# A change to a kernel

A Trainium2 kernel in Tile for eight cores. Each change is traced through the code before it is run; then its result is given, and at the end why.

## The inputs

From the reference program:

~~~python
kernel_name = 'mk_recurrent_d1_jaxref_r4_b4a310'
~~~

The reference program's inputs, by name, type and shape, before any split over the cores:

~~~text
L0_attn_x: bfloat16 [8, 512, 512]
L0_attn_Wq: bfloat16 [512, 512]
L0_attn_Wk: bfloat16 [512, 512]
L0_attn_Wv: bfloat16 [512, 512]
L0_attn_Wo: bfloat16 [512, 512]
L0_ffn_w_fc: bfloat16 [2048, 512]
L0_ffn_w_proj: bfloat16 [512, 2048]
~~~

## The kernel

This version passes the check below.

~~~python
import math
import ml_dtypes
import numpy as np
from concourse import mybir
from concourse.libnrt import PhysicalAddress, get_dma_mask_from_physical, logical_to_physical_core_id
BF = mybir.dt.bfloat16
F32 = mybir.dt.float32
ALU = mybir.AluOpType
ACTF = mybir.ActivationFunctionType
AX = mybir.AxisListType
CORES = ("core_a", "core_b", "hbm")
def input_shard_spec():
    return {
        "L0_attn_x": (CORES, None, None),
        "L0_attn_Wv": (CORES, None),
        "L0_attn_Wo": (CORES, None),
        "L0_ffn_w_fc": (CORES, None),
        "L0_ffn_w_proj": (None, CORES),
    }
def _consts():
    p = np.arange(128)
    t = np.arange(512)
    j = (p % 32) // 2
    inv = np.exp(-math.log(10000.0) * (2.0 * j) / 32.0)
    ang = t[None, :] * inv[:, None]
    sign = np.where(p % 2 == 0, -1.0, 1.0)[:, None]
    table = np.concatenate([np.cos(ang), np.sin(ang) * sign], axis=1)
    return np.eye(128).astype(ml_dtypes.bfloat16), table.astype(ml_dtypes.bfloat16)
def kernel(tc, ins, outs):
    nc = tc.nc
    out = outs[0]
    S = 512
    ET = mybir.EngineType
    x_d = ins["L0_attn_x"][:, :, :].rearrange("b (t p) d -> p (b t) d", p=128)
    w_d = [ins["L0_attn_W" + n][:, :].rearrange("(o p) i -> p o i", p=128) for n in "qk"]
    fc_d = ins["L0_ffn_w_fc"][:, :].rearrange("(o p) i -> p o i", p=128)
    pj_d = ins["L0_ffn_w_proj"][:, :].rearrange("(o p) f -> p o f", p=128)
    id_np, table_np = _consts()
    id_d = nc.inline_tensor(id_np, name="identity")
    cst_d = nc.inline_tensor(table_np, name="rope_table")
    with (
        tc.sbuf_pool(name="big", bufs=1) as big,
        tc.sbuf_pool(name="work", bufs=2) as work,
        tc.sbuf_pool(name="pp", bufs=4) as pp,
        tc.psum_pool(name="ps_s", bufs=2) as ps_s,
        tc.psum_pool(name="ps_mm", bufs=1) as ps_mm,
        tc.psum_pool(name="ps_av", bufs=2) as ps_av,
    ):
        ident = big.tile([128, 128], BF, name="ident")
        x_sb = big.tile([128, 4, S], BF, name="x_sb")
        w_sb = [big.tile([128, 4, 512], BF, name="w_sb%d" % i) for i in range(2)]
        vo_sb = big.tile([128, 512], BF, name="vo_sb")
        allVO = big.tile([128, 8, 4, 128], BF, name="allVO")
        fc_sb = big.tile([128, 2, 512], BF, name="fc_sb")
        pj_sb = big.tile([128, 4, 256], BF, name="pj_sb")
        cst = big.tile([128, 1024], BF, name="cst")
        cos = cst[:, 0:512]
        sin = cst[:, 512:1024]
        counts = big.tile([128, 8], F32, name="counts")
        part_all = big.tile([128, 8, 2], F32, name="part_all")
        allF = big.tile([128, 8, 1024], BF, name="allF")
        allP = big.tile([128, 8, 1028], BF, name="allP")
        ev = [big.tile([128, 8, 512], BF, name="ev%d" % i) for i in range(3)]
        evh = [big.tile([128, 8, 256], BF, name="evh%d" % i) for i in range(2)]
        nc.scalar.preload_act_table_set("gelu_and_others")
        nc.sync.dma_start(out=ident[:], in_=id_d[:, :])
        for tt in range(4):
            nc.sync.dma_start(out=x_sb[:, tt, :], in_=x_d[:, tt, :])
        nc.sync.dma_start(out=w_sb[0][:], in_=w_d[0])
        nc.sync.dma_start(out=fc_sb[:], in_=fc_d)
        nc.sync.dma_start(out=pj_sb[:], in_=pj_d)
        nc.sync.dma_start(out=vo_sb[0:64, :], in_=ins["L0_attn_Wv"][:, :])
        nc.sync.dma_start(out=vo_sb[64:128, :], in_=ins["L0_attn_Wo"][:, :])
        nc.sync.dma_start(out=w_sb[1][:], in_=w_d[1])
        nc.sync.dma_start(out=cst[:], in_=cst_d[:, :])
        for e in evh:
            nc.vector.memset(e[:], 0.0)
        zero = big.tile([128, 128], BF, name="zero")
        nc.gpsimd.memset(zero[:], 0.0)
        mhalf = big.tile([128, 4], F32, name="mhalf")
        nc.gpsimd.memset(mhalf[:], -0.5)
        ones_f = big.tile([128, 128], F32, name="ones_f")
        nc.gpsimd.memset(ones_f[:], 1.0)
        ones_b = big.tile([128, 128], BF, name="ones_b")
        nc.gpsimd.memset(ones_b[:], 1.0)
        v_sb = big.tile([128, 4, 16, 33], BF, name="v_sb")
        nc.gpsimd.memset(v_sb[:, :, :, 32:33], 1.0)
        with (
            tc.collective(
                replica_groups=[list(range(8))],
                shared_outs=[part_all[:], counts[:], allVO[:], allF[:], allP[:]] + [e[:] for e in ev + evh],
                sems=10,
            ) as cc,
            tc.manual_schedule(engines={ET.PE, ET.Activation, ET.DVE, ET.Pool}),
        ):
            sems = cc.sems
            def gather(k, dst, src):
                inc = cc.remote_dma_broadcast_einops(dst, src, remote_sem=sems[k], repeat="R p f -> S p R f")
                cc.wait_inc(sems[k], inc, acquire=[dst])
            stats = big.tile([128, 4, 6], F32, name="stats")
            mv = big.tile([128, 4, 2], F32, name="mv")
            ve2 = big.tile([128, 4], F32, name="ve2")
            rstd2 = big.tile([128, 4], F32, name="rstd2")
            ve1 = big.tile([128, 4], F32, name="ve1")
            rstd1 = big.tile([128, 4], F32, name="rstd1")
            cfac = big.tile([128, 4], F32, name="cfac")
            xf = big.tile([128, 4, S], BF, name="xf")
            xfT = big.tile([128, 4, S], BF, name="xfT")
            wTq = big.tile([128, 4, 512], BF, name="wTq")
            wTk = big.tile([128, 4, 512], BF, name="wTk")
            def ln_stats(tt):
                nc.vector.bn_stats(stats[:, tt, :], x_sb[:, tt, :])
            def ln_moments(tt):
                nc.vector.bn_aggr(mv[:, tt, :], stats[:, tt, :])
            def ln_scale(a, b):
                nc.vector.tensor_scalar(ve2[:, a:b], mv[:, a:b, 1], 1.0 + 1e-6, 1e-11, ALU.mult, ALU.add)
                nc.gpsimd.tensor_tensor(rstd2[:, a:b], ve2[:, a:b], mhalf[:, a:b], ALU.pow)
            def ln_apply(tt):
                nc.vector.tensor_scalar(xf[:, tt, :], x_sb[:, tt, :], mv[:, tt, 0:1], rstd2[:, tt : tt + 1], ALU.subtract, ALU.mult)
            def xf_transpose(tt):
                pt = ps_av.tile([128, 4, 128], BF, name="av")
                for ic in range(4):
                    nc.tensor.transpose(pt[:, ic, :], xf[:, tt, ic * 128 : (ic + 1) * 128], ident[:])
                return pt
            def w_transpose(src, half):
                pt = ps_mm.tile([128, 4, 256], BF, name="m%d" % half)
                for o in range(2):
                    for ic in range(4):
                        nc.tensor.transpose(pt[:, ic, o * 128 : (o + 1) * 128], src[:, half * 2 + o, ic * 128 : (ic + 1) * 128], ident[:])
                return pt
            def tok(tt):
                return slice(tt * 128, (tt + 1) * 128)
            def split(col, name):
                hi = big.tile([128, 4], BF, name=name + "_hi")
                lo = big.tile([128, 4], BF, name=name + "_lo")
                nc.vector.tensor_copy(hi[:], col[:])
                nc.vector.tensor_tensor(lo[:], col[:], hi[:], ALU.subtract)
                return hi, lo
            def row_broadcast(ps, parts):
                for k in range(4):
                    for j, part_k in enumerate(parts):
                        nc.tensor.matmul(ps[:, k * 128 : (k + 1) * 128], part_k[:, k : k + 1].to_broadcast([128, 128]), ident[:], start=j == 0, stop=j == 1)
            warm = ps_s.tile([128, 2, 512], F32, name="s")
            for _ in range(64):
                nc.tensor.matmul(warm[:, 0, 0:128], zero[:], zero[:], start=True, stop=True)
            ln_stats(0)
            ln_stats(1)
            ln_moments(0)
            ln_moments(1)
            ln_stats(2)
            ln_scale(0, 2)
            ln_stats(3)
            ln_moments(2)
            ln_moments(3)
            ln_scale(2, 4)
            ln_apply(0)
            ln_apply(1)
            ln_apply(2)
            ln_apply(3)
            nc.gpsimd.tensor_scalar(ve1[:], mv[:, :, 1], 1e-5, None, ALU.add)
            nc.gpsimd.tensor_tensor(rstd1[:], ve1[:], mhalf[:], ALU.pow)
            nc.gpsimd.tensor_tensor(cfac[:], ve2[:], rstd2[:], ALU.mult)
            nc.gpsimd.tensor_tensor(cfac[:], cfac[:], rstd1[:], ALU.mult)
            def rope_cos(raw):
                qc = work.tile([128, 2, 512], BF, name="qc")
                for k in range(2):
                    nc.gpsimd.tensor_tensor(qc[:, k, :], raw[:, k, :], cosc[:], ALU.mult)
                return qc
            swap = [i ^ 1 for i in range(32)]
            def rope_sin(w, c0, raw, qc):
                sh = pp.tile([128, 2, 512], BF, name="pe")
                nc.vector.stream_shuffle(sh[:].rearrange("p a b -> p (a b)").bitcast(F32), raw[:].rearrange("p a b -> p (a b)").bitcast(F32), swap)
                qs = pp.tile([128, 2, 512], BF, name="pe")
                for k in range(2):
                    nc.vector.tensor_tensor(qs[:, k, :], sh[:, k, :], sinc[:], ALU.mult)
                nc.vector.tensor_tensor(qkT[:, w, c0 : c0 + 2, :], qc[:], qs[:], ALU.add)
            tot = big.tile([128, 2], F32, name="tot")
            gam = big.tile([128, 2], F32, name="gam")
            thr = big.tile([128, 2], F32, name="thr")
            nthr = big.tile([128, 2], F32, name="nthr")
            mineF = big.tile([128, 1024], BF, name="mineF")
            mineP = big.tile([128, 1028], BF, name="mineP")
            def thresholds():
                nc.vector.tensor_reduce(tot[:], part_all[:].rearrange("p r f -> p f r"), AX.X, ALU.add)
                nc.vector.tensor_scalar(nthr[:], tot[:], -0.5 / 1048576.0, -0.5e-6, ALU.mult, ALU.add)
                nc.vector.tensor_scalar(thr[:], tot[:], 0.5 / 1048576.0, 0.5e-6, ALU.mult, ALU.add)
                nc.vector.tensor_scalar(gam[:], tot[:], 1.0 / 1048576.0, None, ALU.mult)
            def ternary(t, k):
                neg = work.tile([128, 1024], BF, name="scr")
                pos = work.tile([128, 1024], BF, name="scr")
                nc.vector.tensor_scalar(neg[:], fpT[:, k, :], nthr[:, k : k + 1], None, ALU.is_lt)
                nc.vector.tensor_scalar(pos[:], fpT[:, k, :], thr[:, k : k + 1], None, ALU.is_gt)
                nc.vector.tensor_tensor(t, pos[:], neg[:], ALU.subtract)
            def values_of(tt):
                ps = ps_mm.tile([128, 512], F32, name="m%d" % (tt % 2))
                for ic in range(4):
                    nc.tensor.matmul(ps[:], xfT[:, ic, tok(tt)], allVO[:, :, ic, 0:64], start=ic == 0, stop=ic == 3)
                nc.scalar.activation(v_sb[:, tt, :, 0:32], ps[:].rearrange("p (h d) -> p h d", h=16), ACTF.Copy, scale=cfac[:, tt : tt + 1])
            def qk(w, c0):
                ps = ps_s.tile([128, 2, 512], F32, name="s")
                wT = (wTq, wTk)[w]
                for k in range(2):
                    c = c0 + k
                    for ic in range(4):
                        nc.tensor.matmul(ps[:, k, :], wT[:, ic, c * 128 : (c + 1) * 128], xfT[:, ic, :], start=ic == 0, stop=ic == 3)
                    yield
                raw = work.tile([128, 2, 512], BF, name="raw", bufs=3)
                nc.scalar.copy(raw[:], ps[:])
                yield raw
            def run(gen):
                for raw in gen:
                    pass
                return raw
            qkT = big.tile([128, 2, 4, S], BF, name="qkT")
            part = big.tile([128, 2], F32, name="part")
            mineVO = big.tile([128, 512], BF, name="mineVO")
            partm = big.tile([128, 2], F32, name="partm")
            fpT = big.tile([128, 2, 1024], BF, name="fpT")
            cosc = big.tile([128, 512], BF, name="cosc")
            sinc = big.tile([128, 512], BF, name="sinc")
            wqa = w_transpose(w_sb[0], 0)
            xp = [xf_transpose(0)]
            nc.scalar.copy(xfT[:, :, tok(0)], xp[0][:])
            nc.scalar.copy(wTq[:, :, 0:256], wqa[:])
            for tt in (1, 2, 3):
                xp.append(xf_transpose(tt))
                nc.vector.tensor_copy(xfT[:, :, tok(tt)], xp[tt][:])
            vop = ps_av.tile([128, 4, 128], BF, name="av")
            for ic in range(4):
                nc.tensor.transpose(vop[:, ic, :], vo_sb[:, ic * 128 : (ic + 1) * 128], ident[:])
            nc.vector.tensor_reduce(part[:, 0:1], fc_sb[:].rearrange("p a b -> p (a b)"), AX.X, ALU.add, apply_absolute_value=True)
            scr = work.tile([128, 1024], BF, name="scr")
            nc.scalar.activation(scr[:], pj_sb[:].rearrange("p a b -> p (a b)"), ACTF.Abs, accum_out=part[:, 1:2])
            nc.scalar.copy(mineVO[:], vop[:].rearrange("p a b -> p (a b)"))
            q0 = qk(0, 0)
            next(q0)
            gp = ps_av.tile([128, 512], F32, name="av")
            nc.tensor.matmul(gp[:, 0:2], ones_f[:], part[:], start=True, stop=True)
            nc.vector.tensor_copy(partm[:], gp[:, 0:2])
            gather(0, part_all[:], partm[:])
            gather(7, allVO[:].rearrange("p r a b -> p r (a b)"), mineVO[:])
            raw_q0 = run(q0)
            cparts = split(cfac, "cfac")
            wqb = w_transpose(w_sb[0], 1)
            nc.vector.tensor_copy(wTq[:, :, 256:512], wqb[:])
            rawT = ps_s.tile([128, 2, 1024], BF, name="s")
            for fo in range(2):
                for ic in range(4):
                    nc.tensor.transpose(rawT[:, 0, ic * 256 + fo * 128 : ic * 256 + fo * 128 + 128], fc_sb[:, fo, ic * 128 : (ic + 1) * 128], ident[:])
            for fo in range(2):
                for oc in range(4):
                    nc.tensor.transpose(rawT[:, 1, fo * 512 + oc * 128 : fo * 512 + (oc + 1) * 128], pj_sb[:, oc, fo * 128 : (fo + 1) * 128], ident[:])
            nc.scalar.copy(fpT[:, 0, :], rawT[:, 0, :])
            nc.scalar.copy(fpT[:, 1, :], rawT[:, 1, :])
            cb = ps_av.tile([128, 512], F32, name="av")
            row_broadcast(cb, cparts)
            nc.vector.tensor_tensor(cosc[:], cb[:], cos, ALU.mult)
            nc.vector.tensor_tensor(sinc[:], cb[:], sin, ALU.mult)
            wka = w_transpose(w_sb[1], 0)
            nc.scalar.copy(wTk[:, :, 0:256], wka[:])
            raw_q1 = run(qk(0, 2))
            thresholds()
            ternary(mineF[:], 0)
            qc_q0 = rope_cos(raw_q0)
            gather(1, allF[:], mineF[:])
            wkb = w_transpose(w_sb[1], 1)
            nc.vector.tensor_copy(wTk[:, :, 256:512], wkb[:])
            raw_k0 = run(qk(1, 0))
            rope_sin(0, 0, raw_q0, qc_q0)
            qc_q1 = rope_cos(raw_q1)
            rope_sin(0, 2, raw_q1, qc_q1)
            raw_k1 = run(qk(1, 2))
            qc_k0 = rope_cos(raw_k0)
            for tt in range(4):
                values_of(tt)
            qc_k1 = rope_cos(raw_k1)
            rope_sin(1, 0, raw_k0, qc_k0)
            rope_sin(1, 2, raw_k1, qc_k1)
            ternary(mineP[:, 0:1024], 1)
            hT = big.tile([128, 16, S], BF, name="hT")
            sums = {}
            def up(r):
                ps = ps_s.tile([128, 2, 512], F32, name="s")
                for fo in range(2):
                    for ic in range(4):
                        o = ic * 256 + fo * 128
                        nc.tensor.matmul(ps[:, fo, :], allF[:, r, o : o + 128], xfT[:, ic, :], start=ic == 0, stop=ic == 3)
                h = hT[:, 2 * r : 2 * r + 2, :]
                nc.scalar.activation(h, ps[:], ACTF.Gelu, scale=gam[:, 0:1])
                h1 = work.tile([128, S], BF, name="h1")
                nc.gpsimd.tensor_tensor(h1[:], hT[:, 2 * r, :], hT[:, 2 * r + 1, :], ALU.add)
                sq = work.tile([128, 2, S], BF, name="sq")
                nc.vector.tensor_tensor(sq[:], h, h, ALU.mult)
                h2 = work.tile([128, S], BF, name="h2")
                nc.vector.tensor_tensor(h2[:], sq[:, 0, :], sq[:, 1, :], ALU.add)
                sums[r] = (h1, h2)
            def hidden_stats(r):
                for k, h in enumerate(sums.pop(r)):
                    for tt in range(4):
                        nc.tensor.matmul(st_ps[:, k, tt : tt + 1], h[:, tok(tt)], ones_b[:, 0:1], start=False, stop=r == 7, skip_group_check=True)
            rs = big.tile([128, 512], F32, name="rs")
            for r in range(8):
                up(r)
                if r == 1:
                    rc = ps_mm.tile([128, 4], F32, name="m0")
                    for oc in range(4):
                        for fo in range(2):
                            o = fo * 512 + oc * 128
                            nc.tensor.matmul(rc[:, oc : oc + 1], mineP[:, o : o + 128], ones_b[:, 0:1], start=fo == 0, stop=fo == 1)
                    nc.vector.tensor_copy(mineP[:, 1024:1028], rc[:])
                    gather(2, allP[:], mineP[:])
                    st_ps = ps_av.tile([128, 2, 4], F32, name="av")
                    nc.tensor.matmul(st_ps[:].rearrange("p a b -> p (a b)"), zero[:], zero[:, 0:8], start=True, stop=False, skip_group_check=True)
                if r >= 2:
                    hidden_stats(r - 2)
                if r == 5:
                    rcs = big.tile([128, 4], F32, name="rcs")
                    nc.vector.tensor_reduce(rcs[:], allP[:, :, 1024:1028].rearrange("p r f -> p f r"), AX.X, ALU.add)
                    rparts = split(rcs, "rcs")
                if r == 7:
                    rb = ps_mm.tile([128, 512], F32, name="m1")
                    row_broadcast(rb, rparts)
                    nc.vector.tensor_copy(rs[:], rb[:])
            nc.scalar.preload_act_table_set("exp_and_others")
            inv_sqrt = 1.0 / math.sqrt(32.0)
            group = {0: 4, 1: 2, 2: 1, 3: 1}
            units = [(qt, c0, group[qt]) for qt in range(4) for c0 in range(0, 4, group[qt])]
            rec_all = big.tile([128, 64], F32, name="rec_all")
            first = [sum(nh * 4 for _, _, nh in units[:u]) for u in range(len(units))]
            recs = [rec_all[:, k : k + nh * 4].rearrange("p (a b c) -> p a b c", b=4, c=1) for k, (_, _, nh) in zip(first, units)]
            pes = {}
            gates = {}
            ctxs = {}
            ctxTs = {}
            pos = {}
            nm = big.tile([128, 4], F32, name="nm")
            hs = big.tile([128, 4], F32, name="hs")
            def scores(u):
                qt, c0, nh = units[u]
                n = qt + 1
                ps = [ps_s.tile([128, 2, 512], F32, name="s") for _ in range(2)]
                for ci in range(nh):
                    for kc in range(n):
                        for j in range(4):
                            o = (ci * n + kc) * 128
                            nc.tensor.matmul(
                                ps[j // 2][:, j % 2, o : o + 128],
                                qkT[j * 32 : j * 32 + 32, 1, c0 + ci, tok(kc)],
                                qkT[j * 32 : j * 32 + 32, 0, c0 + ci, tok(qt)],
                                start=True,
                                stop=True,
                            )
                for half in range(2):
                    pe = pp.tile([128, 2, nh, n, 128], BF, name="pe")
                    nc.scalar.activation(
                        pe[:].rearrange("p b c k q -> p b (c k q)"), ps[half][:, :, 0 : nh * n * 128], ACTF.Exp, scale=inv_sqrt
                    )
                    nc.gpsimd.affine_select(
                        pe[:, :, :, qt, :], pe[:, :, :, qt, :],
                        pattern=[[0, 2], [0, nh], [1, 128]], compare_op=ALU.is_ge, fill=0.0, base=0, channel_multiplier=-1,
                    )
                    pes[u, half] = pe
            def values(u, part):
                qt, c0, nh = units[u]
                n = qt + 1
                nc2 = min(nh, 2)
                av = ps_av.tile([128, nc2, 4, 33], F32, name="av")
                for j in range(4):
                    pe = pes[u, j // 2]
                    for ci in range(nc2):
                        h = (c0 + part * 2 + ci) * 4 + j
                        for kc in range(n):
                            nc.tensor.matmul(av[:, ci, j, :], pe[:, j % 2, part * 2 + ci, kc, :], v_sb[:, kc, h, :], start=kc == 0, stop=kc == n - 1)
                ctx = work.tile([128, nc2, 4, 32], BF, name="ctx")
                rec = recs[u][:, part * 2 : part * 2 + nc2]
                nc.vector.reciprocal(rec, av[:, :, :, 32:33])
                nc.vector.tensor_tensor(ctx[:], av[:, :, :, 0:32], rec.to_broadcast([128, nc2, 4, 32]), ALU.mult)
                ctxs[u, part] = ctx
            def flip(u, part):
                nc2 = min(units[u][2], 2)
                ctx = ctxs.pop((u, part))
                ct = ps_av.tile([128, nc2, 128], BF, name="av")
                for ci in range(nc2):
                    nc.tensor.transpose(ct[:, ci, :], ctx[:, ci].rearrange("p a b -> p (a b)"), ident[:])
                ctxT = work.tile([128, nc2, 128], BF, name="ctxT", bufs=3)
                nc.vector.tensor_copy(ctxT[:], ct[:])
                ctxTs[u, part] = ctxT
            def wo(u, part):
                qt, c0, nh = units[u]
                nc2 = min(nh, 2)
                ctxT = ctxTs.pop((u, part))
                for ci in range(nc2):
                    c = c0 + part * 2 + ci
                    if c == 3:
                        settle(qt)
                    if c == 0:
                        pos[qt] = ps_mm.tile([128, 512], F32, name="m1")
                    po = pos[qt]
                    if qt == 3 and c == 3:
                        for k in range(2):
                            nc.tensor.matmul(po[:, k * 256 : k * 256 + 256], ctxT[:, ci, :], allVO[:, k * 4 : k * 4 + 4, c, 64:128], start=False, stop=True, skip_group_check=True)
                        finish_half(0)
                        finish_half(1)
                    else:
                        nc.tensor.matmul(po[:], ctxT[:, ci, :], allVO[:, :, c, 64:128], start=c == 0, stop=c == 3, skip_group_check=True)
                        if c == 3:
                            finish(qt)
            def gate(qt):
                th, hu = gates[qt]
                g = work.tile([128, 512], BF, name="g", bufs=4)
                nc.vector.scalar_tensor_tensor(g[:], th[:], 1.0, hu[:], ALU.add, ALU.mult)
                gates[qt] = g
            def finish(qt):
                sg = work.tile([128, 512], BF, name="sg")
                nc.vector.tensor_tensor(sg[:], pos[qt][:], gates[qt][:], ALU.mult)
                y = work.tile([128, 512], BF, name="y")
                nc.vector.tensor_tensor(y[:], sg[:], x_sb[:, qt, :], ALU.add)
                gather(3 + qt, ev[qt][:], y[:])
                nc.sync.dma_start(out=out[:, tok(qt), :].rearrange("r p d -> p r d"), in_=ev[qt][:])
            yh = {}
            def finish_half(k):
                cols = slice(k * 256, k * 256 + 256)
                sg = work.tile([128, 256], BF, name="sgh")
                nc.vector.tensor_tensor(sg[:], pos[3][:, cols], gates[3][:, cols], ALU.mult)
                yh[k] = work.tile([128, 256], BF, name="yh")
                nc.vector.tensor_tensor(yh[k][:], sg[:], x_sb[:, 3, cols], ALU.add)
            count = big.tile([128, 1], F32, name="count")
            good = big.tile([128, 1], mybir.dt.int32, name="good")
            def check_sums():
                inside = big.tile([128, 64], F32, name="inside")
                same = big.tile([128, 64], F32, name="same")
                nc.vector.tensor_scalar(inside[:], rec_all[:], 1e-25, 1e25, ALU.max, ALU.min)
                nc.vector.tensor_tensor(same[:], inside[:], rec_all[:], ALU.is_equal)
                nc.vector.tensor_reduce(count[:], same[:], AX.X, ALU.add)
                cp = ps_av.tile([128, 512], F32, name="av")
                nc.tensor.matmul(cp[:, 0:1], ones_f[:], count[:], start=True, stop=True)
                nc.vector.tensor_copy(count[:], cp[:, 0:1])
                gather(9, counts[:].rearrange("p (r f) -> p r f", f=1), count[:])
            def total_good():
                nc.vector.tensor_reduce(count[:], counts[:], AX.X, ALU.add)
                nc.vector.tensor_copy(good[:], count[:])
            def send_last():
                pair = (sems[6], sems[8])
                for arm in tc.SwitchCoreId([ET.Pool], n=512):
                    node, base = arm.pa.node_id, arm.logical - arm.logical % 8
                    cores = [logical_to_physical_core_id(base + r, node, trn_type="TRN2") for r in range(8)]
                    masks = [get_dma_mask_from_physical(c, cores[0]) for c in cores]
                    to, me = PhysicalAddress.from_phys(cores[0]), arm.logical % 8
                    for k in range(2):
                        cc.remote_dma(evh[k][:, me, :], yh[k][:], remote_sem=pair[k], pid=to.pnc, routing_id=to.rid, dma_engine_mask=masks[me])
                    if me == 0:
                        for k in range(2):
                            cc.wait_inc(pair[k], sum(bin(m).count("1") for m in masks), acquire=[evh[k][:]])
                for k in range(2):
                    nc.sync.dma_start(out=out[:, tok(3), k * 256 : k * 256 + 256].rearrange("r p d -> p r d"), in_=evh[k][:])
            def norm_mean():
                nc.vector.tensor_scalar(nm[:], st_ps[:, 0, :], -1.0 / 2048.0, None, ALU.mult)
            def norm_scale():
                hv = big.tile([128, 4], F32, name="hv")
                hq = big.tile([128, 4], F32, name="hq")
                nc.vector.tensor_scalar(hv[:], st_ps[:, 1, :], 1.0 / 2048.0, None, ALU.mult)
                nc.vector.tensor_tensor(hq[:], nm[:], nm[:], ALU.mult)
                nc.vector.tensor_tensor(hv[:], hv[:], hq[:], ALU.subtract)
                nc.vector.tensor_scalar(hv[:], hv[:], 0.0, 1e-6, ALU.max, ALU.add)
                nc.gpsimd.tensor_tensor(hs[:], hv[:], mhalf[:], ALU.pow)
            def down(qt):
                ps = ps_mm.tile([128, 512], F32, name="m0")
                for c in range(16):
                    nc.tensor.matmul(ps[:], hT[:, c, tok(qt)], allP[:, c // 2, (c % 2) * 512 : (c % 2) * 512 + 512], start=c == 0, stop=c == 15)
                    if c < 15:
                        yield
                u = work.tile([128, 512], F32, name="u")
                nc.vector.scalar_tensor_tensor(u[:], rs[:], nm[:, qt : qt + 1], ps[:], ALU.mult, ALU.add)
                if qt == 0:
                    nc.vector.tensor_scalar(hs[:], hs[:], gam[:, 1:2], 0.5, ALU.mult, ALU.mult)
                th = work.tile([128, 512], F32, name="th")
                nc.scalar.activation(th[:], u[:], ACTF.Tanh, scale=hs[:, qt : qt + 1])
                hu = work.tile([128, 512], BF, name="hu")
                nc.vector.tensor_scalar(hu[:], u[:], hs[:, qt : qt + 1], None, ALU.mult)
                gates[qt] = (th, hu)
                yield
            steps = [gen for qt in range(4) for gen in [down(qt)] * 16]
            progress = [0]
            owed = [0]
            def fill(k):
                k = min(k + owed[0], len(steps))
                owed[0] = 0
                for i in range(k):
                    next(steps.pop(0))
                    progress[0] += 1
                    if progress[0] % 16 == 0:
                        owed[0] = k - i - 1
                        return
            gated = [0]
            def gate_ready():
                while gated[0] < 4 and (progress[0] >= 16 * (gated[0] + 1) + 2 or not steps):
                    gate(gated[0])
                    gated[0] += 1
            hidden_stats(6)
            fill(5)
            scores(0)
            hidden_stats(7)
            norm_mean()
            norm_scale()
            fill(9)
            last = len(units) - 1
            ready = []
            def flip_ready():
                for it in ready:
                    flip(*it)
            def wo_ready():
                for it in ready:
                    wo(*it)
                ready.clear()
            def settle(qt):
                while progress[0] < 16 * (qt + 1):
                    fill(16 * (qt + 1) - progress[0])
                while gated[0] <= qt:
                    gate(gated[0])
                    gated[0] += 1
            for u, (qt, c0, nh) in enumerate(units):
                if u < last:
                    scores(u + 1)
                flip_ready()
                gate_ready()
                a, b = {0: (1, 2)}.get(u, (2, 3)) if u < last else (0, 0)
                fill(a)
                for part in range((nh + 1) // 2):
                    values(u, part)
                    if part == 0:
                        wo_ready()
                    fill(b)
                for part in range((nh + 1) // 2):
                    ready.append((u, part))
            flip_ready()
            gate_ready()
            check_sums()
            wo_ready()
            send_last()
            total_good()
            n_good = nc.values_load(good[0:1, 0:1], min_val=0, max_val=65536, skip_runtime_bounds_check_because="a count of 65536 comparisons")
        with tc.If(n_good < 65536):
            ys = [big.tile([128, 512], BF, name="ys%d" % qt) for qt in range(4)]
            def slow_tile(qt):
                n = qt + 1
                po = ps_mm.tile([128, 512], F32, name="m1")
                for c in range(4):
                    ctx = work.tile([128, 1, 4, 32], BF, name="ctx")
                    for j in range(4):
                        rows = slice(j * 32, j * 32 + 32)
                        ps = ps_s.tile([128, 2, 512], F32, name="s")
                        nc.tensor.matmul(ps[:, 0, 0 : n * 128], qkT[rows, 0, c, tok(qt)], qkT[rows, 1, c, 0 : n * 128], start=True, stop=True)
                        sc = work.tile([128, 512], F32, name="u")
                        nc.scalar.copy(sc[:, 0 : n * 128], ps[:, 0, 0 : n * 128])
                        nc.gpsimd.affine_select(
                            sc[:, tok(qt)], sc[:, tok(qt)],
                            pattern=[[-1, 128]], compare_op=ALU.is_ge, fill=-3e38, base=0, channel_multiplier=1,
                        )
                        top = work.tile([128, 2], F32, name="top")
                        nc.vector.tensor_reduce(top[:, 0:1], sc[:, 0 : n * 128], AX.X, ALU.max)
                        nc.vector.tensor_scalar(top[:, 1:2], top[:, 0:1], -inv_sqrt, None, ALU.mult)
                        pe = pp.tile([128, 4, 128], BF, name="pe")
                        nc.scalar.activation(
                            pe[:, 0:n, :].rearrange("p a b -> p (a b)"), sc[:, 0 : n * 128], ACTF.Exp, scale=inv_sqrt, bias=top[:, 1:2]
                        )
                        tp = ps_av.tile([128, 4, 128], BF, name="av")
                        for kc in range(n):
                            nc.tensor.transpose(tp[:, kc, :], pe[:, kc, :], ident[:])
                        pT = pp.tile([128, 4, 128], BF, name="pe")
                        nc.vector.tensor_copy(pT[:, 0:n, :], tp[:, 0:n, :])
                        av = ps_av.tile([128, 33], F32, name="av")
                        for kc in range(n):
                            nc.tensor.matmul(av[:], pT[:, kc, :], v_sb[:, kc, c * 4 + j, :], start=kc == 0, stop=kc == n - 1)
                        inv = work.tile([128, 1], F32, name="inv")
                        nc.vector.reciprocal(inv[:], av[:, 32:33])
                        nc.vector.tensor_scalar(ctx[:, 0, j, :], av[:, 0:32], inv[:, 0:1], None, ALU.mult)
                    ct = ps_av.tile([128, 128], BF, name="av")
                    nc.tensor.transpose(ct[:], ctx[:, 0].rearrange("p a b -> p (a b)"), ident[:])
                    ctxT = work.tile([128, 1, 128], BF, name="ctxT", bufs=3)
                    nc.vector.tensor_copy(ctxT[:, 0, :], ct[:])
                    nc.tensor.matmul(po[:], ctxT[:, 0, :], allVO[:, :, c, 64:128], start=c == 0, stop=c == 3)
                sg = work.tile([128, 512], BF, name="sg")
                nc.vector.tensor_tensor(sg[:], po[:], gates[qt][:], ALU.mult)
                nc.vector.tensor_tensor(ys[qt][:], sg[:], x_sb[:, qt, :], ALU.add)
            for qt in range(4):
                slow_tile(qt)
            all_ys = [e[:] for e in ev] + [allF[:, :, 0:512]]
            with tc.collective(replica_groups=[list(range(8))], shared_outs=all_ys, sems=4) as cc:
                for qt in range(4):
                    inc = cc.remote_dma_broadcast_einops(all_ys[qt], ys[qt][:], remote_sem=cc.sems[qt], repeat="R p f -> S p R f")
                    cc.wait_inc(cc.sems[qt], inc, acquire=[all_ys[qt]])
                    nc.sync.dma_start(out=out[:, tok(qt), :].rearrange("r p d -> p r d"), in_=all_ys[qt])
~~~

## The check

Each version is built for the chip and then run in the instruction-level simulator with its race detector on. The run must end, and the outputs must be finite and agree with the reference within bounds. A version can fail by a data race, a semaphore race, a deadlock, NaN or inf, wrong values, a read of memory that it has not written, or a refusal by the build. The simulator fills memory that was never written with NaN and refuses most reads of bytes that still belong to an earlier tile. Tile gives a tile its slot at its first write; tiles of one tag take their slots in the order in which the code first writes them, while other ready work may be reordered; a deadlock over slots is found when the kernel is built.

## Change 1, to the kernel above

~~~diff
--- before.py
+++ after.py
@@ -63,10 +63,11 @@
         ev = [big.tile([128, 8, 512], BF, name="ev%d" % i) for i in range(3)]
         evh = [big.tile([128, 8, 256], BF, name="evh%d" % i) for i in range(2)]
         nc.scalar.preload_act_table_set("gelu_and_others")
-        nc.sync.dma_start(out=ident[:], in_=id_d[:, :])
         for tt in range(4):
             nc.sync.dma_start(out=x_sb[:, tt, :], in_=x_d[:, tt, :])
-        nc.sync.dma_start(out=w_sb[0][:], in_=w_d[0])
+        nc.sync.dma_start(out=ident[:], in_=id_d[:, :])
+        nc.sync.dma_start(out=w_sb[0][:, 0:2], in_=w_d[0][:, 0:2])
+        nc.sync.dma_start(out=w_sb[0][:, 2:4], in_=w_d[0][:, 2:4])
         nc.sync.dma_start(out=fc_sb[:], in_=fc_d)
         nc.sync.dma_start(out=pj_sb[:], in_=pj_d)
         nc.sync.dma_start(out=vo_sb[0:64, :], in_=ins["L0_attn_Wv"][:, :])
@@ -101,6 +102,7 @@
             mv = big.tile([128, 4, 2], F32, name="mv")
             ve2 = big.tile([128, 4], F32, name="ve2")
             rstd2 = big.tile([128, 4], F32, name="rstd2")
+            shift = big.tile([128, 4], F32, name="shift")
             ve1 = big.tile([128, 4], F32, name="ve1")
             rstd1 = big.tile([128, 4], F32, name="rstd1")
             cfac = big.tile([128, 4], F32, name="cfac")
@@ -115,13 +117,16 @@
             def ln_scale(a, b):
                 nc.vector.tensor_scalar(ve2[:, a:b], mv[:, a:b, 1], 1.0 + 1e-6, 1e-11, ALU.mult, ALU.add)
                 nc.gpsimd.tensor_tensor(rstd2[:, a:b], ve2[:, a:b], mhalf[:, a:b], ALU.pow)
+            def ln_shift(a, b):
+                nc.vector.scalar_tensor_tensor(shift[:, a:b], mv[:, a:b, 0], -1.0, rstd2[:, a:b], ALU.mult, ALU.mult)
             def ln_apply(tt):
-                nc.vector.tensor_scalar(xf[:, tt, :], x_sb[:, tt, :], mv[:, tt, 0:1], rstd2[:, tt : tt + 1], ALU.subtract, ALU.mult)
-            def xf_transpose(tt):
-                pt = ps_av.tile([128, 4, 128], BF, name="av")
+                if tt % 2 == 0:
+                    nc.vector.tensor_scalar(xf[:, tt, :], x_sb[:, tt, :], mv[:, tt, 0:1], rstd2[:, tt : tt + 1], ALU.subtract, ALU.mult)
+                else:
+                    nc.scalar.activation(xf[:, tt, :], x_sb[:, tt, :], ACTF.Identity, scale=rstd2[:, tt : tt + 1], bias=shift[:, tt : tt + 1])
+            def xf_transpose(tt, pt):
                 for ic in range(4):
                     nc.tensor.transpose(pt[:, ic, :], xf[:, tt, ic * 128 : (ic + 1) * 128], ident[:])
-                return pt
             def w_transpose(src, half):
                 pt = ps_mm.tile([128, 4, 256], BF, name="m%d" % half)
                 for o in range(2):
@@ -141,22 +146,22 @@
                     for j, part_k in enumerate(parts):
                         nc.tensor.matmul(ps[:, k * 128 : (k + 1) * 128], part_k[:, k : k + 1].to_broadcast([128, 128]), ident[:], start=j == 0, stop=j == 1)
             warm = ps_s.tile([128, 2, 512], F32, name="s")
-            for _ in range(64):
+            for _ in range(38):
                 nc.tensor.matmul(warm[:, 0, 0:128], zero[:], zero[:], start=True, stop=True)
             ln_stats(0)
             ln_stats(1)
             ln_moments(0)
             ln_moments(1)
+            ln_scale(0, 2)
             ln_stats(2)
-            ln_scale(0, 2)
             ln_stats(3)
             ln_moments(2)
             ln_moments(3)
             ln_scale(2, 4)
+            ln_shift(0, 2)
             ln_apply(0)
-            ln_apply(1)
+            ln_shift(2, 4)
             ln_apply(2)
-            ln_apply(3)
             nc.gpsimd.tensor_scalar(ve1[:], mv[:, :, 1], 1e-5, None, ALU.add)
             nc.gpsimd.tensor_tensor(rstd1[:], ve1[:], mhalf[:], ALU.pow)
             nc.gpsimd.tensor_tensor(cfac[:], ve2[:], rstd2[:], ALU.mult)
@@ -218,13 +223,30 @@
             fpT = big.tile([128, 2, 1024], BF, name="fpT")
             cosc = big.tile([128, 512], BF, name="cosc")
             sinc = big.tile([128, 512], BF, name="sinc")
+            xp = [ps_av.tile([128, 4, 128], BF, name="av") for _ in range(2)]
             wqa = w_transpose(w_sb[0], 0)
-            xp = [xf_transpose(0)]
-            nc.scalar.copy(xfT[:, :, tok(0)], xp[0][:])
-            nc.scalar.copy(wTq[:, :, 0:256], wqa[:])
-            for tt in (1, 2, 3):
-                xp.append(xf_transpose(tt))
-                nc.vector.tensor_copy(xfT[:, :, tok(tt)], xp[tt][:])
+            nc.scalar.copy(wTq[:, :, 0:128], wqa[:, :, 0:128])
+            ln_apply(1)
+            wqb = w_transpose(w_sb[0], 1)
+            xf_transpose(0, xp[0])
+            nc.vector.tensor_copy(xfT[:, :, tok(0)], xp[0][:])
+            xf_transpose(1, xp[1])
+            ln_apply(3)
+            nc.scalar.copy(xfT[:, :, tok(1)], xp[1][:])
+            nc.scalar.copy(wTq[:, :, 128:256], wqa[:, :, 128:256])
+            xs = ps_s.tile([128, 2, 2, 4, 128], BF, name="s")
+            rawT = ps_s.tile([128, 2, 1024], BF, name="s")
+            for fo in range(2):
+                for ic in range(4):
+                    nc.tensor.transpose(rawT[:, 0, ic * 256 + fo * 128 : ic * 256 + fo * 128 + 128], fc_sb[:, fo, ic * 128 : (ic + 1) * 128], ident[:])
+            for k in range(2):
+                xf_transpose(2 + k, xs[:, k, 0])
+                nc.vector.tensor_copy(xfT[:, :, tok(2 + k)], xs[:, k, 0])
+            nc.vector.tensor_copy(wTq[:, :, 256:512], wqb[:])
+            for fo in range(2):
+                for oc in range(4):
+                    nc.tensor.transpose(rawT[:, 1, fo * 512 + oc * 128 : fo * 512 + (oc + 1) * 128], pj_sb[:, oc, fo * 128 : (fo + 1) * 128], ident[:])
+            nc.scalar.copy(fpT[:, 0, :], rawT[:, 0, :])
             vop = ps_av.tile([128, 4, 128], BF, name="av")
             for ic in range(4):
                 nc.tensor.transpose(vop[:, ic, :], vo_sb[:, ic * 128 : (ic + 1) * 128], ident[:])
@@ -234,35 +256,26 @@
             nc.scalar.copy(mineVO[:], vop[:].rearrange("p a b -> p (a b)"))
             q0 = qk(0, 0)
             next(q0)
+            next(q0)
             gp = ps_av.tile([128, 512], F32, name="av")
             nc.tensor.matmul(gp[:, 0:2], ones_f[:], part[:], start=True, stop=True)
             nc.vector.tensor_copy(partm[:], gp[:, 0:2])
             gather(0, part_all[:], partm[:])
             gather(7, allVO[:].rearrange("p r a b -> p r (a b)"), mineVO[:])
+            cparts = split(cfac, "cfac")
             raw_q0 = run(q0)
-            cparts = split(cfac, "cfac")
-            wqb = w_transpose(w_sb[0], 1)
-            nc.vector.tensor_copy(wTq[:, :, 256:512], wqb[:])
-            rawT = ps_s.tile([128, 2, 1024], BF, name="s")
-            for fo in range(2):
-                for ic in range(4):
-                    nc.tensor.transpose(rawT[:, 0, ic * 256 + fo * 128 : ic * 256 + fo * 128 + 128], fc_sb[:, fo, ic * 128 : (ic + 1) * 128], ident[:])
-            for fo in range(2):
-                for oc in range(4):
-                    nc.tensor.transpose(rawT[:, 1, fo * 512 + oc * 128 : fo * 512 + (oc + 1) * 128], pj_sb[:, oc, fo * 128 : (fo + 1) * 128], ident[:])
-            nc.scalar.copy(fpT[:, 0, :], rawT[:, 0, :])
             nc.scalar.copy(fpT[:, 1, :], rawT[:, 1, :])
             cb = ps_av.tile([128, 512], F32, name="av")
             row_broadcast(cb, cparts)
-            nc.vector.tensor_tensor(cosc[:], cb[:], cos, ALU.mult)
-            nc.vector.tensor_tensor(sinc[:], cb[:], sin, ALU.mult)
             wka = w_transpose(w_sb[1], 0)
             nc.scalar.copy(wTk[:, :, 0:256], wka[:])
             raw_q1 = run(qk(0, 2))
             thresholds()
             ternary(mineF[:], 0)
+            nc.vector.tensor_tensor(cosc[:], cb[:], cos, ALU.mult)
+            nc.vector.tensor_tensor(sinc[:], cb[:], sin, ALU.mult)
+            gather(1, allF[:], mineF[:])
             qc_q0 = rope_cos(raw_q0)
-            gather(1, allF[:], mineF[:])
             wkb = w_transpose(w_sb[1], 1)
             nc.vector.tensor_copy(wTk[:, :, 256:512], wkb[:])
             raw_k0 = run(qk(1, 0))
@@ -287,13 +300,16 @@
                         nc.tensor.matmul(ps[:, fo, :], allF[:, r, o : o + 128], xfT[:, ic, :], start=ic == 0, stop=ic == 3)
                 h = hT[:, 2 * r : 2 * r + 2, :]
                 nc.scalar.activation(h, ps[:], ACTF.Gelu, scale=gam[:, 0:1])
-                h1 = work.tile([128, S], BF, name="h1")
+                h1 = work.tile([128, S], BF, name="h1", bufs=3)
                 nc.gpsimd.tensor_tensor(h1[:], hT[:, 2 * r, :], hT[:, 2 * r + 1, :], ALU.add)
                 sq = work.tile([128, 2, S], BF, name="sq")
                 nc.vector.tensor_tensor(sq[:], h, h, ALU.mult)
-                h2 = work.tile([128, S], BF, name="h2")
+                h2 = work.tile([128, S], BF, name="h2", bufs=3)
                 nc.vector.tensor_tensor(h2[:], sq[:, 0, :], sq[:, 1, :], ALU.add)
                 sums[r] = (h1, h2)
+                if r % 2:
+                    for a, b in zip(sums[r - 1], sums[r]):
+                        nc.vector.tensor_tensor(b[:], a[:], b[:], ALU.add)
             def hidden_stats(r):
                 for k, h in enumerate(sums.pop(r)):
                     for tt in range(4):
@@ -311,7 +327,7 @@
                     gather(2, allP[:], mineP[:])
                     st_ps = ps_av.tile([128, 2, 4], F32, name="av")
                     nc.tensor.matmul(st_ps[:].rearrange("p a b -> p (a b)"), zero[:], zero[:, 0:8], start=True, stop=False, skip_group_check=True)
-                if r >= 2:
+                if r in (3, 5, 7):
                     hidden_stats(r - 2)
                 if r == 5:
                     rcs = big.tile([128, 4], F32, name="rcs")
@@ -496,7 +512,6 @@
                 while gated[0] < 4 and (progress[0] >= 16 * (gated[0] + 1) + 2 or not steps):
                     gate(gated[0])
                     gated[0] += 1
-            hidden_stats(6)
             fill(5)
             scores(0)
             hidden_stats(7)
@@ -540,7 +555,7 @@
             total_good()
             n_good = nc.values_load(good[0:1, 0:1], min_val=0, max_val=65536, skip_runtime_bounds_check_because="a count of 65536 comparisons")
         with tc.If(n_good < 65536):
-            ys = [big.tile([128, 512], BF, name="ys%d" % qt) for qt in range(4)]
+            ys = [hT[:, qt, :] for qt in range(4)]
             def slow_tile(qt):
                 n = qt + 1
                 po = ps_mm.tile([128, 512], F32, name="m1")
@@ -581,12 +596,12 @@
                     nc.tensor.matmul(po[:], ctxT[:, 0, :], allVO[:, :, c, 64:128], start=c == 0, stop=c == 3)
                 sg = work.tile([128, 512], BF, name="sg")
                 nc.vector.tensor_tensor(sg[:], po[:], gates[qt][:], ALU.mult)
-                nc.vector.tensor_tensor(ys[qt][:], sg[:], x_sb[:, qt, :], ALU.add)
+                nc.vector.tensor_tensor(ys[qt], sg[:], x_sb[:, qt, :], ALU.add)
             for qt in range(4):
                 slow_tile(qt)
             all_ys = [e[:] for e in ev] + [allF[:, :, 0:512]]
             with tc.collective(replica_groups=[list(range(8))], shared_outs=all_ys, sems=4) as cc:
                 for qt in range(4):
-                    inc = cc.remote_dma_broadcast_einops(all_ys[qt], ys[qt][:], remote_sem=cc.sems[qt], repeat="R p f -> S p R f")
+                    inc = cc.remote_dma_broadcast_einops(all_ys[qt], ys[qt], remote_sem=cc.sems[qt], repeat="R p f -> S p R f")
                     cc.wait_inc(cc.sems[qt], inc, acquire=[all_ys[qt]])
                     nc.sync.dma_start(out=out[:, tok(qt), :].rearrange("r p d -> p r d"), in_=all_ys[qt])
~~~

### Trace

1. The hunks in diff order.
 - DMAs: `ident` loads after the `x_sb` tiles, and `w_sb[0]` is loaded in two halves.
 - `shift` [128,4] F32 is new, with `ln_shift`. `ln_apply` sends odd tiles to ScalarE as `ACTF.Identity`. `xf_transpose` takes its target as an argument.
 - Warm matmuls go from 64 to 38. `ln_scale(0, 2)` moves up. `ln_apply(1)` and `ln_apply(3)` leave the block.
 - The prologue is reordered over tags "av", "m0", "m1" and "s". New PSUM tile `xs`; `rawT` and `wqb` move up.
 - `next(q0)` runs twice, `split` moves, the `cosc`/`sinc` products follow `ternary`, and `gather(1)` precedes `rope_cos`.
 - `h1`/`h2` get `bufs=3`, pairs are added in place, and `hidden_stats` runs for r = 1, 3, 5, 7.
 - `ys` becomes four slices of `hT`.

2. DMAs. `w_sb[0][:, 0:2]` and `[:, 2:4]` cover all four o. `w_transpose(src, half)` reads `src[:, half * 2 + o, ...]`, so half 0 reads o = 0, 1 and half 1 reads 2, 3. All bytes are written before their reads, with waits drawn by Tile. `ident` is still written in full before any transpose.

3. LayerNorm arithmetic. `ln_shift` gives (mean * -1) * rstd2. ScalarE computes func(scale*in + bias), so the odd tiles get x*rstd2 - mean*rstd2, which equals (x - mean)*rstd2. Scale and bias are [128,1] F32 operands, legal on that engine. Is Identity in the active table set? The Trainium skill, page "ScalarE: Activation LUTs", states that cheap functions such as identity and copy appear in every set, so no wrong table is read.

4. Order of those writes. DVE runs: stats, moments, both `ln_scale` calls, `ln_shift(0, 2)`, `ln_apply(0)`, `ln_shift(2, 4)`, `ln_apply(2)`. Pool runs both pow operations ahead of `ve1`. `ln_apply(1)` reads shift column 1 and `ln_apply(3)` column 3, both written earlier under that name. `xf_transpose(1, ...)` follows `ln_apply(1)`, while `xf_transpose(3, ...)` follows `ln_apply(3)`. Nothing unwritten is read.

5. Tag "s", two slots of 4096 bytes. `xs` is 2*2*4*128*2 = 4096 bytes, or two banks; `xs[:, k, 0]` occupies the first 1024 bytes of bank k and the other half is never read. `xs` is named before `rawT`, but `rawT` is written first by the fc transposes. First writes run: `warm`, `rawT`, `xs`, q0's `ps`.
 `warm` takes one slot and `rawT` the other. `xs` needs `warm` gone, and nothing reads `warm`, so its last matmul ends it.

6. Can q0's `ps` deadlock? `rawT` is held until `nc.scalar.copy(fpT[:, 1, :], rawT[:, 1, :])`, which stands after `raw_q0 = run(q0)` on ScalarE. If q0 had to have `rawT`'s slot, ScalarE would wait on PE and PE on ScalarE. However, slots are taken from a free pool, and `xs` is freed by the two DVE copies into `xfT`, which depend only on `xf_transpose(2)` and `(3)`. So q0 takes the slot that `xs` leaves. q1 then needs either q0's slot (after the raw copy) or `rawT`'s (after `fpT[:, 1]`); both copies precede the `wTk` copy on ScalarE and need only earlier PE work. No cycle.

7. Tag "av", two slots. First writes: xp[0], xp[1], vop, gp, cb, then `st_ps` at r = 1. vop needs xp[0]'s DVE copy or xp[1]'s ScalarE copy. gp needs one more release, both of which sit before it. cb takes vop's slot after `mineVO`, or gp's after `partm`. cb is now held through `thresholds()`, which wait on gather 0, but the next "av" writer is `st_ps`, well after `cosc` and `sinc`. Closed.

8. Tags "m0" and "m1", one slot each. `wqa` is read twice: columns 0:128 early, 128:256 after `xfT` tok(1). `wka` follows both. `wqb` is emptied by the DVE copy into `wTq[:, :, 256:512]`, and `wkb` comes later. `wTq` columns 0:256 are whole before q0 (c = 0, 1), and 256:512 before `qk(0, 2)`.

9. Cross-engine walk of the prologue. ScalarE: wTq 0:128, apply 1, apply 3, xfT tok 1, wTq 128:256, fpT 0, Abs, mineVO, raw_q0, fpT 1. PE: wqa, wqb, x0, x1, fc, x2, x3, pj, vo, q0, gp. Apply 3 waits on `shift(2, 4)` from DVE, which precedes every DVE copy of a transpose, so no loop arises. xfT tok 0 to 3 are all filled before q0 reads `xfT[:, ic, :]`.
 Bank conflicts: PE fills `xs` bank 1 while DVE may read bank 0, which are different banks; the Tile dependencies order any same-bank pair of two engines within a tile.

10. The generator. `qk` yields after k = 0, after k = 1, then yields `raw`. Two `next` calls consume both empty yields, and `run(q0)` makes the copy and returns `raw`. Correct.

11. Later moves. `rope_cos(raw_q0)` reads `cosc`, written two DVE lines before; `rope_sin` reads `sinc` likewise. `gather(1)` waits on `mineF` and peers reach the same line after gather 0 only, so putting it ahead of `rope_cos` on Pool closes no cycle among cores. Semaphore indices are unchanged and each still has its one use.

12. Pair sums. At r = 1, `sums[1]` becomes h_0 + h_1 for both rows of the zip; r = 3, 5, 7 likewise. `hidden_stats` runs at r = 3, 5, 7 for 1, 3, 5, then 7 after `scores(0)`. All eight ranks enter exactly once, and `stop=r == 7` still falls on the last. `st_ps` was opened at r = 1 with zeros and `start=True`. Is a slot short? Tiles 0, 1, 2 fill three; tile 3 needs 0, released by the add at r = 1. Tile 4 needs 1 or 2, released by `hidden_stats(1)` and by the add at r = 3. Tiles 5, 6 and 7 follow the same pattern. The added BF rounding is one step per pair, about 2^-9 relative and averaged over 2048 terms, which is small.
 The in-place add has input and output at the same addresses, element for element, in a two-input op without a 2-port mode; no half overlap arises.

13. `ys` in `hT`. `slow_tile` reads qkT, v_sb, allVO, gates, x_sb, never `hT`; every `down` was drained before. Slices are [128,512] BF, as the tiles were. Space falls by 4096 bytes and grows by 2048 plus 16.

14. Forecast: no fault is found. The riskiest place is the `rawT` slot held past q0; the DVE copies that free `xs`, `nc.vector.tensor_copy(xfT[:, :, tok(2 + k)], xs[:, k, 0])`, close it. A pass is expected, with the slot order of tag "s" as the remaining doubt.

Verdict before the run: it passes the check (chance of passing: 82 in 100).

### Result

The version passed the check.

## Why change 1 passed

A near version was refused by the build:

~~~text
ValueError: Not enough space for pool "pp" with 8 kb per partition, max_allocated=0 in MemoryType.SB. There was 6.03125 kb per partition left
Pool allocated at kernel.py:55
~~~

From that version to this one (the hunks that bear on the fault; 6 others are left out):

~~~diff
--- before.py
+++ after.py
@@ -553,5 +556,5 @@
             n_good = nc.values_load(good[0:1, 0:1], min_val=0, max_val=65536, skip_runtime_bounds_check_because="a count of 65536 comparisons")
         with tc.If(n_good < 65536):
-            ys = [big.tile([128, 512], BF, name="ys%d" % qt) for qt in range(4)]
+            ys = [hT[:, qt, :] for qt in range(4)]
             def slow_tile(qt):
                 n = qt + 1
@@ -594,5 +597,5 @@
                 sg = work.tile([128, 512], BF, name="sg")
                 nc.vector.tensor_tensor(sg[:], po[:], gates[qt][:], ALU.mult)
-                nc.vector.tensor_tensor(ys[qt][:], sg[:], x_sb[:, qt, :], ALU.add)
+                nc.vector.tensor_tensor(ys[qt], sg[:], x_sb[:, qt, :], ALU.add)
             for qt in range(4):
                 slow_tile(qt)
@@ -600,5 +603,5 @@
             with tc.collective(replica_groups=[list(range(8))], shared_outs=all_ys, sems=4) as cc:
                 for qt in range(4):
-                    inc = cc.remote_dma_broadcast_einops(all_ys[qt], ys[qt][:], remote_sem=cc.sems[qt], repeat="R p f -> S p R f")
+                    inc = cc.remote_dma_broadcast_einops(all_ys[qt], ys[qt], remote_sem=cc.sems[qt], repeat="R p f -> S p R f")
                     cc.wait_inc(cc.sems[qt], inc, acquire=[all_ys[qt]])
                     nc.sync.dma_start(out=out[:, tok(qt), :].rearrange("r p d -> p r d"), in_=all_ys[qt])
~~~

The place that could most easily have broken is SBUF space. The near version was refused: `pp` needs 8 KiB per partition and 6.03125 KiB were left. The tag `pe` accounts for that need: [128, 2, 512] bf16 is 2048 bytes, times four buffers.

The lines that differ and matter are `ys`. `big.tile([128, 512], BF, name="ys%d" % qt)` makes four tiles of 1024 bytes in `big`, each with its own name, so 4096 bytes stay reserved for the fallback arm. `ys = [hT[:, qt, :] for qt in range(4)]` reserves none. Putting 4 KiB back gives 10.03125 KiB, which holds 8 with 2.03125 to spare.

The change itself adds 1024 bytes each for `h1` and `h2` through `bufs=3`, and `shift`, 16 bytes in a slot padded to 32: 2080 bytes in all. If the near version already held all of these additions, which the printed hunks do not show, the original kernel had 6.03125 KiB plus 2080 bytes, or 8.0625 KiB, left for `pp` with `ys` still in `big` (arithmetic, not run).

The alias is sound. Every `down`, the last reader of `hT`, is drained before the arm, and `slow_tile` never reads `hT`. The deciding rule, that pools must fit the partition, comes from the message; padding to 32 bytes comes from the Tile rules.

On a chip. No chip run of this version is shown, and a pass in the simulator leaves that open.

The trace in hindsight. The forecast was right. Step 13 decided it: it saw that `ys` leaves `big` and that `hT` is dead by then. It did not sum the space against the limit, and step 14 named the `rawT` slot as the riskiest place, whereas the run shows that the space freed by `ys` is what let the pools fit.

Step 13 is false in "grows by 2048 plus 16": `shift` holds 16 bytes but takes 32, so the growth is 2080.

The doubt over tag `s` in step 14 is settled for the build and the simulator, since this version built and ran. No other step rested on left-out lines.

To carry over. When a change adds buffers and moves tiles of a rarely taken arm onto a dead buffer, add up the named tiles of the whole kernel in bytes, arms included, and check that the last reader of the reused buffer has finished.
